# Layer-norm moment scratch in a hand-synchronised linear-attention and mixture-of-experts block kernel

A Trainium2 kernel in raw Bass, reviewed for correctness before it was run.

## The reference

~~~python
import numpy as np
import jax
import jax.numpy as jnp
def _softmax(x, axis=-1):
    return jax.nn.softmax(x, axis=axis)
def _gelu(x):
    return jax.nn.gelu(x, approximate=True)
def _silu(x):
    return jax.nn.silu(x)
def _sigmoid(x):
    return jax.nn.sigmoid(x)
def _layernorm(x, axis=-1, eps=1e-05):
    m = jnp.mean(x, axis=axis, keepdims=True)
    v = jnp.var(x, axis=axis, keepdims=True)
    return (x - m) / jnp.sqrt(v + eps)
def _scatter_add(tgt, idx, src, axis=0):
    return tgt.at[idx].add(src)
def _segment_sum(src, seg, n):
    return jax.ops.segment_sum(src, seg, n)
kernel_name = 'mk_seq_preln_d1_jaxref_r8_93ebb0'
def setup_inputs(seed: int=0):
    np.random.seed(seed)
    _w = jnp.asarray
    def _L0_attn_setup():
        import jax, jax.numpy as jnp
        import numpy as np
        from jax import lax
        N_EMBD = 128
        N_HEAD = 16
        HEAD_DIM = N_EMBD // N_HEAD
        EPS = 1e-06
        B, T = (4, 256)
        def _feature_map(x):
            return jax.nn.elu(x) + 1.0
        key = jax.random.key(seed)
        ks = jax.random.split(key, 5)
        scale = 1.0 / np.sqrt(N_EMBD)
        return {'x': jax.random.normal(ks[0], (B, T, N_EMBD), jnp.float32), 'W_attn': jax.random.normal(ks[1], (N_EMBD, 3 * N_EMBD), jnp.float32) * scale, 'b_attn': jax.random.normal(ks[2], (3 * N_EMBD,), jnp.float32) * 0.01, 'W_proj': jax.random.normal(ks[3], (N_EMBD, N_EMBD), jnp.float32) * scale, 'b_proj': jax.random.normal(ks[4], (N_EMBD,), jnp.float32) * 0.01}
    _L0_attn_in = _L0_attn_setup()
    def _L0_ffn_setup():
        import jax, jax.numpy as jnp
        import numpy as np
        B, S, D = (4, 256, 128)
        EXP = 4
        H = EXP * D
        E = 8
        TOP_K = 2
        key = jax.random.key(seed)
        ks = jax.random.split(key, 8)
        scale1 = 1.0 / np.sqrt(D)
        scale2 = 1.0 / np.sqrt(H)
        x = jax.random.normal(ks[0], (B, S, D), dtype=jnp.float32)
        W1 = jax.random.uniform(ks[1], (E, D, H), jnp.float32, -scale1, scale1)
        b1 = jax.random.uniform(ks[2], (E, H), jnp.float32, -scale1, scale1)
        W2 = jax.random.uniform(ks[3], (E, H, D), jnp.float32, -scale2, scale2)
        b2 = jax.random.uniform(ks[4], (E, D), jnp.float32, -scale2, scale2)
        Wr = jax.random.uniform(ks[5], (D, E), jnp.float32, -scale1, scale1)
        br = jax.random.uniform(ks[6], (E,), jnp.float32, -scale1, scale1)
        return {'input_emb': x, 'W1': W1, 'b1': b1, 'W2': W2, 'b2': b2, 'Wr': Wr, 'br': br}
    _L0_ffn_in = _L0_ffn_setup()
    _d = {'L0_attn_x': _L0_attn_in['x'], 'L0_attn_W_attn': _L0_attn_in['W_attn'], 'L0_attn_b_attn': _L0_attn_in['b_attn'], 'L0_attn_W_proj': _L0_attn_in['W_proj'], 'L0_attn_b_proj': _L0_attn_in['b_proj'], 'L0_ffn_W1': _L0_ffn_in['W1'], 'L0_ffn_b1': _L0_ffn_in['b1'], 'L0_ffn_W2': _L0_ffn_in['W2'], 'L0_ffn_b2': _L0_ffn_in['b2'], 'L0_ffn_Wr': _L0_ffn_in['Wr'], 'L0_ffn_br': _L0_ffn_in['br']}
    _x0 = _d['L0_attn_x']
    _d['L0_attn_x'] = jax.random.normal(jax.random.fold_in(jax.random.key(seed), 1), (16, 256, 128), dtype=_x0.dtype)
    del _x0
    return _d
def reference(L0_attn_x, L0_attn_W_attn, L0_attn_b_attn, L0_attn_W_proj, L0_attn_b_proj, L0_ffn_W1, L0_ffn_b1, L0_ffn_W2, L0_ffn_b2, L0_ffn_Wr, L0_ffn_br):
    def _L0_attn_ref(x, W_attn, b_attn, W_proj, b_proj):
        import jax, jax.numpy as jnp
        import numpy as np
        from jax import lax
        N_EMBD = 128
        N_HEAD = 16
        HEAD_DIM = N_EMBD // N_HEAD
        EPS = 1e-06
        B, T = (4, 256)
        def _feature_map(x):
            return jax.nn.elu(x) + 1.0
        Bb, Tt, C = x.shape
        qkv = x @ W_attn + b_attn
        q, k, v = jnp.split(qkv, 3, axis=-1)
        def to_heads(t):
            return t.reshape(Bb, Tt, N_HEAD, HEAD_DIM).transpose(1, 0, 2, 3)
        q = _feature_map(to_heads(q))
        k = _feature_map(to_heads(k))
        v = to_heads(v)
        def step(carry, inp):
            kv, ksum = carry
            qt, kt, vt = inp
            kv = kv + kt[..., :, None] * vt[..., None, :]
            ksum = ksum + kt
            num = jnp.einsum('bhi,bhij->bhj', qt, kv)
            den = jnp.einsum('bhi,bhi->bh', qt, ksum)[..., None] + EPS
            return ((kv, ksum), num / den)
        init = (jnp.zeros((Bb, N_HEAD, HEAD_DIM, HEAD_DIM), x.dtype), jnp.zeros((Bb, N_HEAD, HEAD_DIM), x.dtype))
        _, y = lax.scan(step, init, (q, k, v))
        y = y.transpose(1, 0, 2, 3).reshape(Bb, Tt, C)
        return y @ W_proj + b_proj
    def _L0_ffn_ref(input_emb, W1, b1, W2, b2, Wr, br):
        import jax, jax.numpy as jnp
        import numpy as np
        B, S, D = (4, 256, 128)
        EXP = 4
        H = EXP * D
        E = 8
        TOP_K = 2
        logits = jnp.einsum('bsd,de->bse', input_emb, Wr) + br
        route_w = jax.nn.softmax(logits, axis=-1)
        _, topk_idx = jax.lax.top_k(route_w, TOP_K)
        mask = jax.nn.one_hot(topk_idx, E, dtype=route_w.dtype).sum(-2)
        routed = route_w * mask
        routed = routed / routed.sum(axis=-1, keepdims=True)
        h = jax.nn.relu(jnp.einsum('bsd,edh->ebsh', input_emb, W1) + b1[:, None, None, :])
        expert_out = jnp.einsum('ebsh,ehd->ebsd', h, W2) + b2[:, None, None, :]
        return jnp.einsum('bse,ebsd->bsd', routed, expert_out)
    x = L0_attn_x
    x = x + _L0_attn_ref(_layernorm(x, axis=-1), L0_attn_W_attn, L0_attn_b_attn, L0_attn_W_proj, L0_attn_b_proj)
    x = x + _L0_ffn_ref(_layernorm(x, axis=-1), L0_ffn_W1, L0_ffn_b1, L0_ffn_W2, L0_ffn_b2, L0_ffn_Wr, L0_ffn_br)
    return x
_drawn_inputs = setup_inputs
def setup_inputs(seed=0):
    import zlib
    import numpy as np
    out = dict(_drawn_inputs(seed))
    spreads = {}
    factors = {'L0_attn_b_attn': 3.594, 'L0_attn_b_proj': 3.761, 'L0_ffn_b1': 3.826, 'L0_ffn_b2': 3.225}
    for name, (base, spread) in spreads.items():
        noise = np.random.default_rng([zlib.crc32(name.encode()), seed]).standard_normal(out[name].shape)
        drawn = base * np.exp(spread * noise) if base else spread * noise
        out[name] = jnp.asarray(drawn.astype(out[name].dtype))
    for name, factor in factors.items():
        out[name] = (out[name] * factor).astype(out[name].dtype)
    return out
~~~

## The kernel before

This version failed with a data race:

~~~text
RaceCondition: Single-core race (core 0)
WRITE(lnt) without proper synchronization with prior op READ(lnt) which is DVE instruction #37, but this WRITE is only synchronized with DVE instructions through #36.
Prior Instruction I-994 : DVE TensorScalarPtr wait:S[chain]>=2 out=[dt.float32@lnt_set+96:[[192, 128], [1, 32]]] in=[dt.float32@lnt_set:[[192, 128], [1, 32]], 0.5] op0=AluOpType.mult reverse0=False op1=AluOpType.bypass reverse1=False apply_transpose=False is_tensor_scalar_addr=False is_scalar_tensor_tensor=False is_tensor_tensor_scan=False negate_second_output=False 
Current Instruction I-995 : DVE TensorScalarPtr out=[dt.float32@lnt_set:[[192, 128], [1, 32]]] in=[dt.float32@lnt_set+64:[[192, 128], [1, 32]], 0.0078125, dt.float32@lnt_set+160:[[192, 128], [1, 32]]] op0=AluOpType.mult reverse0=False op1=AluOpType.add reverse1=False apply_transpose=False is_tensor_scalar_addr=False is_scalar_tensor_tensor=True is_tensor_tensor_scan=False negate_second_output=False  update:S[chain]++1
~~~

~~~python
from contextlib import ExitStack
import concourse.bass as bass
from concourse import mybir
F32 = mybir.dt.float32
F16 = mybir.dt.float16
BF16 = mybir.dt.bfloat16
I32 = mybir.dt.int32
ALU = mybir.AluOpType
ACT = mybir.ActivationFunctionType
AX = mybir.AxisListType
def block_kernel(nc, x_d, wqkv_d, bqkv_d, wproj_d, bproj_d, w1_d, b1_d, w2_d, b2_d, wr_d, br_d, out_d):
    P = 128
    SEQS, T, D = x_d.shape
    NT = SEQS * T // P
    U = SEQS
    TPU = T // P
    H, DH = 16, D // 16
    E, _, HID = w1_d.shape
    HC = HID // P
    DV = DH + 1
    KV = DV * DH
    LN_EPS, DEN_EPS = 1e-5, 1e-6
    LOADS = 4
    TPL = NT // LOADS
    assert TPU == 2 and D == P and U % 2 == 0
    HEADS = [(0, 6), (6, 11), (11, 16)]
    X_SCALE = 2.0 ** 11
    W_TOP = 2.0 ** 9
    H_TOP = 2.0 ** 14
    TOK = 512
    NB = NT * P // TOK
    SUB = TOK // P
    xv = x_d.rearrange("s (a p) d -> p (s a) d", p=P)
    ov = out_d.rearrange("s (a p) d -> p (s a) d", p=P)
    with ExitStack() as ctx:
        def sb(name, shape, dt=F32):
            return ctx.enter_context(nc.sbuf_tensor(name, shape, dt))
        def sem(name):
            return ctx.enter_context(nc.semaphore(name))
        ps = ctx.enter_context(nc.psum_tensor("ps", [P, 8, 512], F32))
        x = sb("x", [P, NT, D])
        wqkv = sb("wqkv", [P, 3 * D])
        bqkv = sb("bqkv", [P, 3 * D])
        wproj = sb("wproj", [P, D])
        bproj = sb("bproj", [P, D])
        wr = sb("wr", [P, E])
        br = sb("br", [P, E])
        w1h = sb("w1h", [P, E, HID], F16)
        w1l = sb("w1l", [P, E, HID], F16)
        w2h = sb("w2h", [P, E, HC, D], F16)
        w2l = sb("w2l", [P, E, HC, D], F16)
        wf = sb("wf", [P, 2, E * HID])
        b1r = sb("b1r", [E * HC, P])
        b1T = sb("b1T", [P, E * HC])
        b1s = sb("b1s", [P, E * HC])
        b2p = sb("b2p", [3, E, D], BF16)
        ones3 = sb("ones3", [3, P], BF16)
        ident = sb("ident", [P, P])
        tri = sb("tri", [P, P])
        ones = sb("ones", [P, P])
        neghalf = sb("neghalf", [P, NT])
        iota_i = sb("iota_i", [P, E], I32)
        iota = sb("iota", [P, E])
        st = sb("st", [P, NT, 6])
        lnt = sb("lnt", [P, 6, NT])
        rstd = sb("rstd", [P, 2, NT])
        xn_s = sb("xn_s", [P, 2, TPU, D])
        xT_s = sb("xT_s", [P, 2, T])
        work = sb("work", [P, 2 * H * KV])
        qk = sb("qk", [P, NT, 2 * D])
        vaug = sb("vaug", [P, NT, H, DV])
        kv_s = sb("kv_s", [P, 2, TPU, H, KV])
        nd = sb("nd", [P, NT, H * DV])
        rd = sb("rd", [P, NT, H])
        lg = sb("lg", [P, NT, E])
        r8 = sb("r8", [P, 5, NT, E])
        r1 = sb("r1", [P, 8, NT])
        routed = sb("routed", [P, NT, E])
        b2hml = sb("b2hml", [1, 3, E * D], BF16)
        sc = sb("sc", [P, 24])
        ndf = nd[:, :, :].rearrange("p t n -> p (t n)")
        xTh = ndf[:, 0:NT * P // 2].bitcast(F16)
        xTl = ndf[:, NT * P // 2:NT * P].bitcast(F16)
        b2r = ndf[0:1, 0:E * D]
        b2s = ndf[0:1, E * D:2 * E * D]
        b2f = ndf[0:1, 2 * E * D:3 * E * D]
        te = work[:, 0:4 * T * 2].rearrange("p (w a t d) -> p w a t d", w=2, a=2, t=TPU)
        t_s, e_s = te[:, 0], te[:, 1]
        m_s = work[:, :].rearrange("p (a n) -> p a n", a=2)
        h32 = qk[:, 0:16, :].rearrange("p (b c n) d -> p b c (n d)", b=2, c=HC)
        hh = vaug[:, 0:15, :, :].rearrange("p t h d -> p (t h d)")[:, 0:2048].bitcast(F16).rearrange(
            "p (b c n) -> p b c n", b=2, c=HC)
        hl = vaug[:, 15:31, :, :].rearrange("p t h d -> p (t h d)")[:, 0:2048].bitcast(F16).rearrange(
            "p (b c n) -> p b c n", b=2, c=HC)
        x_in = [sem(f"x_in{g}") for g in range(LOADS)]
        wq_in = sem("wq_in")
        w1_in = sem("w1_in")
        w2_in = sem("w2_in")
        small_in = [sem(f"small_in{g}") for g in range(7)]
        const_done = sem("const_done")
        chain = sem("chain")
        pchain = sem("pchain")
        achain = sem("achain")
        stats_done = sem("stats_done")
        rstd_done = sem("rstd_done")
        bn_done = sem("bn_done")
        norm_done = sem("norm_done")
        xT_done = sem("xT_done")
        xT_out = sem("xT_out")
        qkv_done = sem("qkv_done")
        qkv_free = sem("qkv_free")
        t_done = sem("t_done")
        relu_done = sem("relu_done")
        exp_done = sem("exp_done")
        phi_done = sem("phi_done")
        kv_done = sem("kv_done")
        pfx_done = sem("pfx_done")
        m_done = sem("m_done")
        red_done = sem("red_done")
        xb_done = sem("xb_done")
        y_done = sem("y_done")
        yT_done = sem("yT_done")
        yT_out = sem("yT_out")
        proj_done = sem("proj_done")
        x2_done = sem("x2_done")
        var2_done = sem("var2_done")
        norm2_done = sem("norm2_done")
        x2T_done = sem("x2T_done")
        x2T_out = sem("x2T_out")
        xh_done = sem("xh_done")
        xl_done = sem("xl_done")
        lg_done = sem("lg_done")
        lgs_done = sem("lgs_done")
        gap_done = sem("gap_done")
        gexp_done = sem("gexp_done")
        routed_done = sem("routed_done")
        b1T_done = sem("b1T_done")
        b1T_out = sem("b1T_out")
        wabs_done = sem("wabs_done")
        wmax_done = sem("wmax_done")
        wall_done = sem("wall_done")
        scale_done = sem("scale_done")
        whi_done = sem("whi_done")
        wlo_done = sem("wlo_done")
        b2_done = sem("b2_done")
        b2_in = sem("b2_in")
        up_done = sem("up_done")
        relu1_done = sem("relu1_done")
        hi_done = sem("hi_done")
        lo_done = sem("lo_done")
        down_done = sem("down_done")
        acc_done = sem("acc_done")
        out_done = sem("out_done")
        block = ctx.enter_context(nc.Block())
        def units(eng, body, first, end):
            with eng.Fori(first // 2, end // 2) as it:
                for par in range(2):
                    body(it * 2 + par, par)
        def tiles(t, u):
            return t[:, bass.ds(u * TPU, TPU)]
        @block.sync
        def _(sp):
            for g in range(LOADS):
                sp.dma_start(x[:, g * TPL:(g + 1) * TPL, :], xv[:, g * TPL:(g + 1) * TPL, :]).then_inc(x_in[g], 16)
            sp.dma_start(wf[:, 0, :].rearrange("p (e h) -> p e h", e=E), w1_d.rearrange("e d h -> d e h")).then_inc(w1_in, 16)
            sp.dma_start(wf[:, 1, :].rearrange("p (e c d) -> p e c d", e=E, c=HC),
                         w2_d.rearrange("e (c p) d -> p e c d", p=P)).then_inc(w2_in, 16)
            sp.wait_ge(b2_done, 1)
            for r in range(3):
                sp.dma_start(b2p[r:r + 1, :, :].rearrange("p e d -> p (e d)"), b2hml[0:1, r, :]).then_inc(b2_in, 16)
            for b in range(NB):
                sp.wait_ge(acc_done, (b + 1) * E * SUB + 2 * SUB)
                sp.dma_start(ov[:, b * SUB:(b + 1) * SUB, :], x[:, b * SUB:(b + 1) * SUB, :]).then_inc(out_done, 16)
            sp.wait_ge(out_done, 16 * NB)
        @block.gpsimd
        def _(pool):
            nc.gpsimd.memset(ident[:], 0.0).then_inc(pchain, 1)
            nc.gpsimd.memset(ones[:], 1.0).then_inc(pchain, 1)
            nc.gpsimd.memset(ones3[:], 1.0).then_inc(const_done, 1)
            nc.gpsimd.memset(neghalf[:], -0.5).then_inc(const_done, 1)
            nc.gpsimd.memset(vaug[:, :, :, DH:DV], 1.0).then_inc(const_done, 1)
            nc.gpsimd.iota(iota_i[:], [[1, E]], base=0, channel_multiplier=0).then_inc(pchain, 1)
            pool.wait_ge(pchain, 3)
            nc.gpsimd.affine_select(out=ident[:], in_=ident[:], compare_op=ALU.not_equal, fill=1.0, base=0,
                                    pattern=[[-1, P]], channel_multiplier=1).then_inc(const_done, 1)
            nc.gpsimd.affine_select(out=tri[:], in_=ones[:], compare_op=ALU.is_ge, fill=0.0, base=0,
                                    pattern=[[1, P]], channel_multiplier=-1).then_inc(const_done, 1)
            nc.gpsimd.tensor_copy(iota[:], iota_i[:]).then_inc(const_done, 1)
            pool.wait_ge(const_done, 6)
            pool.wait_ge(stats_done, 1)
            nc.gpsimd.tensor_tensor(rstd[:, 0, :], lnt[:, 4, :], neghalf[:], ALU.pow).then_inc(rstd_done, 1)
            def kv_products(u, par):
                pool.wait_ge(phi_done, u + 1)
                pool.wait_ge(pfx_done, u * 2 + 2)
                for a in range(TPU):
                    k = qk[:, bass.ds(u * TPU + a, 1), D:2 * D].rearrange("p a (h i) -> p (a h) i", i=DH)
                    v = vaug[:, bass.ds(u * TPU + a, 1), :, :].rearrange("p a h j -> p (a h) j")
                    nc.gpsimd.tensor_tensor(kv_s[:, par, a].rearrange("p h (j i) -> p h j i", j=DV),
                                            k.unsqueeze(2).broadcast_to([P, H, DV, DH]),
                                            v.unsqueeze(3).broadcast_to([P, H, DV, DH]), ALU.mult).then_inc(kv_done, 1)
            units(pool, kv_products, 0, U // 2)
            pool.wait_ge(wmax_done, 3)
            nc.gpsimd.partition_all_reduce(sc[:, 4:7], sc[:, 0:3], P, bass.bass_isa.ReduceOp.max).then_inc(wall_done, 1)
            units(pool, kv_products, U // 2, U)
            pool.wait_ge(small_in[1], 16)
            for g in range(LOADS):
                xg = x[:, g * TPL:(g + 1) * TPL, :]
                nc.gpsimd.tensor_tensor(xg, xg, bproj[:, :].unsqueeze(1).broadcast_to([P, TPL, D]), ALU.add).then_inc(xb_done, 1)
            pool.wait_ge(var2_done, 1)
            nc.gpsimd.tensor_tensor(rstd[:, 1, :], lnt[:, 4, :], neghalf[:], ALU.pow).then_inc(rstd_done, 1)
        @block.scalar
        def _(act):
            act.dma_start(wqkv[:, :], wqkv_d).then_inc(wq_in, 16)
            act.dma_start(bqkv[:, :], bqkv_d.partition_broadcast(P)).then_inc(small_in[0], 16)
            act.dma_start(bproj[:, :], bproj_d.partition_broadcast(P)).then_inc(small_in[1], 16)
            act.dma_start(wproj[:, :], wproj_d).then_inc(small_in[2], 16)
            act.dma_start(wr[:, :], wr_d).then_inc(small_in[3], 16)
            act.dma_start(br[:, :], br_d.partition_broadcast(P)).then_inc(small_in[4], 16)
            act.dma_start(b1r[:, :], b1_d.rearrange("e (c p) -> (e c) p", p=P)).then_inc(small_in[5], 16)
            act.dma_start(b2r, b2_d.rearrange("e d -> (e d)").unsqueeze(0)).then_inc(small_in[6], 16)
            act.wait_ge(b1T_done, 1)
            nc.scalar.activation(b1T[:, :], ps[:, 6, 0:E * HC], ACT.Copy).then_inc(b1T_out, 1)
            act.wait_ge(b1T_out, 1)
            def copy_xT(u, par):
                act.wait_ge(xT_done, u + 1)
                nc.scalar.activation(xT_s[:, par, :], ps[:, par, 0:T], ACT.Copy).then_inc(xT_out, 1)
            copy_xT(0, 0)
            copy_xT(1, 1)
            def features(it, last):
                for par in range(2):
                    u = it * 2 + par
                    act.wait_ge(t_done, u + 1)
                    nc.scalar.activation(e_s[:, par], t_s[:, par], ACT.Relu, scale=-1.0).then_inc(relu_done, 1)
                    act.wait_ge(relu_done, u + 1)
                    nc.scalar.activation(e_s[:, par], e_s[:, par], ACT.Exp, scale=-1.0).then_inc(exp_done, 1)
                if not last:
                    for par in range(2):
                        copy_xT(it * 2 + par + 2, par)
            with act.Fori(0, U // 2 - 1) as it:
                features(it, False)
            features(U // 2 - 1, True)
            act.wait_ge(w1_in, 16)
            nc.scalar.activation(w1h[:].rearrange("p e h -> p (e h)").bitcast(BF16), wf[:, 0], ACT.Abs).then_inc(wabs_done, 1)
            act.wait_ge(w2_in, 16)
            nc.scalar.activation(w2h[:].rearrange("p e c d -> p (e c d)").bitcast(BF16), wf[:, 1], ACT.Abs).then_inc(wabs_done, 1)
            nc.scalar.activation(b1s[:], b1T[:], ACT.Abs).then_inc(wabs_done, 1)
            act.wait_ge(scale_done, 1)
            nc.scalar.activation(w1h[:].rearrange("p e h -> p (e h)"), wf[:, 0], ACT.Copy, scale=sc[:, 12:13]).then_inc(whi_done, 1)
            nc.scalar.activation(w2h[:].rearrange("p e c d -> p (e c d)"), wf[:, 1], ACT.Copy, scale=sc[:, 13:14]).then_inc(whi_done, 1)
            nc.scalar.activation(b1s[:], b1T[:], ACT.Copy, scale=sc[:, 17:18]).then_inc(achain, 1)
            def copy_yT(u, par):
                act.wait_ge(yT_done, u + 1)
                act.wait_ge(proj_done, u + 1)
                nc.scalar.activation(xT_s[:, par, :], ps[:, par, 0:T], ACT.Copy).then_inc(yT_out, 1)
            units(act, copy_yT, 0, U)
            def copy_x2T(u, par):
                act.wait_ge(x2T_done, u + 1)
                act.wait_ge(lg_done, u + 1)
                act.wait_ge(xl_done, u + 1)
                nc.scalar.activation(xT_s[:, par, :], ps[:, 4 + par, 0:T], ACT.Copy).then_inc(x2T_out, 1)
                nc.scalar.activation(xTh[:, bass.ds(u * T, T)], ps[:, 4 + par, 0:T], ACT.Copy, scale=X_SCALE).then_inc(xh_done, 1)
            units(act, copy_x2T, 0, U)
            act.wait_ge(gap_done, 1)
            nc.scalar.activation(r1[:, 4, :], r1[:, 3, :], ACT.Exp).then_inc(gexp_done, 1)
            act.wait_ge(achain, 1)
            def hidden(b, e):
                for c in range(HC):
                    n = b * (E * HC) + (e * HC + c)
                    act.wait_ge(up_done, n + 1)
                    act.wait_ge(lo_done, n + 1)
                    nc.scalar.activation(h32[:, e % 2, c], ps[:, c, :], ACT.Relu, bias=b1s[:, e * HC + c:e * HC + c + 1],
                                         scale=sc[:, 18:19]).then_inc(relu1_done, 1)
                    act.wait_ge(relu1_done, n + HC + 1)
                    act.wait_ge(down_done, b * E + (e + 1))
                    nc.scalar.activation(hh[:, e % 2, c], h32[:, e % 2, c], ACT.Copy).then_inc(hi_done, 1)
            with act.Fori(0, NB) as b:
                for e in range(E):
                    hidden(b, e)
        @block.vector
        def _(dve):
            count = {"chain": 0}
            def link(ins):
                count["chain"] += 1
                ins.then_inc(chain, 1)
                dve.wait_ge(chain, count["chain"])
            for s, n in ((qkv_free, 4), (pfx_done, 2), (m_done, 2), (red_done, 2), (proj_done, 2), (lg_done, 2),
                         (xl_done, 2), (x2_done, 2), (lgs_done, 2), (relu1_done, HC), (lo_done, 2 * HC), (down_done, 2),
                         (acc_done, 2 * SUB)):
                dve.sem_inc(s, n)
            for g in range(LOADS):
                dve.wait_ge(x_in[g], 16)
                with dve.Fori(0, TPL // 4) as i:
                    for j in range(4):
                        t = i * 4 + (j + g * TPL)
                        nc.vector.bn_stats(st[:, bass.ds(t, 1), :].rearrange("p a s -> p (a s)"),
                                           x[:, bass.ds(t, 1), :].rearrange("p a d -> p (a d)")).then_inc(bn_done, 1)
            dve.wait_ge(bn_done, NT)
            def moments():
                me, qe, mo, qo = (st[:, :, c] for c in (1, 2, 4, 5))
                nc.vector.tensor_tensor(lnt[:, 0, :], me, mo, ALU.add)
                link(nc.vector.tensor_tensor(lnt[:, 1, :], me, mo, ALU.subtract))
                nc.vector.tensor_tensor(lnt[:, 2, :], qe, qo, ALU.add)
                link(nc.vector.scalar_tensor_tensor(out=lnt[:, 5, :], in0=lnt[:, 1, :], scalar=0.25, in1=lnt[:, 1, :],
                                                    op0=ALU.mult, op1=ALU.mult))
                nc.vector.tensor_scalar(lnt[:, 3, :], lnt[:, 0, :], 0.5, None, ALU.mult)
                link(nc.vector.scalar_tensor_tensor(out=lnt[:, 0, :], in0=lnt[:, 2, :], scalar=1.0 / D, in1=lnt[:, 5, :],
                                                    op0=ALU.mult, op1=ALU.add))
                return nc.vector.tensor_scalar(lnt[:, 4, :], lnt[:, 0, :], LN_EPS, None, ALU.add)
            moments().then_inc(stats_done, 1)
            dve.wait_ge(stats_done, 1)
            dve.wait_ge(rstd_done, 1)
            def norm(u, par, which, done):
                for a in range(TPU):
                    t = u * TPU + a
                    ins = nc.vector.tensor_scalar(xn_s[:, par, a], x[:, bass.ds(t, 1), :].rearrange("p a d -> p (a d)"),
                                                  lnt[:, 3, bass.ds(t, 1)], rstd[:, which, bass.ds(t, 1)],
                                                  ALU.subtract, ALU.mult)
                ins.then_inc(done, 1)
            norm(0, 0, 0, norm_done)
            norm(1, 1, 0, norm_done)
            dve.wait_ge(small_in[0], 16)
            dve.wait_ge(const_done, 6)
            def project_in(it, last):
                for par in range(2):
                    u = it * 2 + par
                    pq = ps[:, 2 + 2 * par:4 + 2 * par, :]
                    dve.wait_ge(qkv_done, u + 1)
                    nc.vector.tensor_tensor(t_s[:, par], pq[:, :, 0:2 * D],
                                            bqkv[:, 0:2 * D].unsqueeze(1).broadcast_to([P, TPU, 2 * D]),
                                            ALU.add).then_inc(t_done, 1)
                    nc.vector.tensor_tensor(tiles(vaug, u)[:, :, :, 0:DH],
                                            pq[:, :, 2 * D:3 * D].rearrange("p a (h j) -> p a h j", j=DH),
                                            bqkv[:, 2 * D:3 * D].rearrange("p (h j) -> p h j", j=DH).unsqueeze(1)
                                            .broadcast_to([P, TPU, H, DH]), ALU.add).then_inc(qkv_free, 2)
                if not last:
                    for par in range(2):
                        norm(it * 2 + par + 2, par, 0, norm_done)
                for par in range(2):
                    u = it * 2 + par
                    dve.wait_ge(exp_done, u + 1)
                    nc.vector.scalar_tensor_tensor(out=tiles(qk, u), in0=t_s[:, par], scalar=0.0, in1=e_s[:, par],
                                                   op0=ALU.max, op1=ALU.add).then_inc(phi_done, 1)
            with dve.Fori(0, U // 2 - 1) as it:
                project_in(it, False)
            project_in(U // 2 - 1, True)
            for n, w in enumerate((w1h[:].rearrange("p e h -> p (e h)").bitcast(BF16),
                                   w2h[:].rearrange("p e c d -> p (e c d)").bitcast(BF16), b1s[:])):
                dve.wait_ge(wabs_done, n + 1)
                nc.vector.tensor_reduce(sc[:, n:n + 1], w, AX.X, ALU.max).then_inc(wmax_done, 1)
            dve.wait_ge(wall_done, 1)
            i32 = lambda a, b: sc[:, a:b].bitcast(I32)
            EXPONENT = 0x7F800000
            link(nc.vector.tensor_scalar(sc[:, 8:10], sc[:, 4:6], 1e-18, None, ALU.max))
            link(nc.vector.tensor_scalar(i32(10, 12), i32(8, 10), EXPONENT, None, ALU.bitwise_and))
            link(nc.vector.reciprocal(sc[:, 8:10], sc[:, 10:12]))
            link(nc.vector.tensor_scalar(sc[:, 12:14], sc[:, 8:10], W_TOP, None, ALU.mult))
            link(nc.vector.scalar_tensor_tensor(out=sc[:, 14:15], in0=sc[:, 10:11], scalar=2.0 * D, in1=sc[:, 6:7],
                                                op0=ALU.mult, op1=ALU.add))
            link(nc.vector.tensor_scalar(i32(15, 16), i32(14, 15), EXPONENT, None, ALU.bitwise_and))
            link(nc.vector.reciprocal(sc[:, 16:17], sc[:, 15:16]))
            link(nc.vector.tensor_scalar(sc[:, 17:18], sc[:, 16:17], H_TOP, None, ALU.mult))
            nc.vector.scalar_tensor_tensor(out=sc[:, 18:19], in0=sc[:, 17:18], scalar=1.0 / (W_TOP * X_SCALE),
                                           in1=sc[:, 10:11], op0=ALU.mult, op1=ALU.mult)
            link(nc.vector.tensor_tensor(sc[:, 19:20], sc[:, 17:18], sc[:, 13:14], ALU.mult))
            nc.vector.reciprocal(sc[:, 20:21], sc[:, 19:20]).then_inc(scale_done, 1)
            dve.wait_ge(small_in[6], 16)
            link(nc.vector.tensor_scalar(b2s, b2r, sc[0:1, 19:20], None, ALU.mult))
            link(nc.vector.tensor_copy(b2hml[:, 0], b2s))
            link(nc.vector.tensor_tensor(b2f, b2s, b2hml[:, 0], ALU.subtract))
            link(nc.vector.tensor_copy(b2hml[:, 1], b2f))
            nc.vector.tensor_tensor(b2hml[:, 2], b2f, b2hml[:, 1], ALU.subtract).then_inc(b2_done, 1)
            dve.wait_ge(b2_done, 1)
            def attend(u, par):
                for a in range(TPU):
                    t = u * TPU + a
                    dve.wait_ge(pfx_done, t + 3)
                    dve.wait_ge(red_done, t + 1)
                    q = qk[:, bass.ds(t, 1), 0:D].rearrange("p a (h i) -> p (a h) i", i=DH)
                    for g, (h0, h1) in enumerate(HEADS):
                        n = h1 - h0
                        ins = nc.vector.tensor_tensor(
                            m_s[:, a, h0 * KV:h1 * KV].rearrange("p (h j i) -> p h j i", j=DV, i=DH),
                            ps[:, 3 * a + g, 0:n * KV].rearrange("p (h j i) -> p h j i", j=DV, i=DH),
                            q[:, h0:h1, :].unsqueeze(2).broadcast_to([P, n, DV, DH]), ALU.mult)
                    ins.then_inc(m_done, 1)
                for a in range(TPU):
                    t = u * TPU + a
                    dve.wait_ge(m_done, t + 3)
                    nc.vector.tensor_reduce(nd[:, bass.ds(t, 1), :].rearrange("p a n -> p (a n)"),
                                            m_s[:, a].rearrange("p (n i) -> p n i", i=DH), AX.X, ALU.add).then_inc(red_done, 1)
            units(dve, attend, 0, U)
            dve.wait_ge(red_done, NT + 2)
            ndv = nd[:, :, :].rearrange("p t (h j) -> p t h j", j=DV)
            link(nc.vector.tensor_scalar(rd[:, :, :], ndv[:, :, :, DH], DEN_EPS, None, ALU.add))
            link(nc.vector.reciprocal(rd[:, :, :], rd[:, :, :]))
            dve.wait_ge(xb_done, LOADS)
            def quotient(u, par):
                nc.vector.tensor_tensor(xn_s[:, par].rearrange("p a (h j) -> p a h j", j=DH),
                                        tiles(ndv, u)[:, :, :, 0:DH],
                                        tiles(rd, u).unsqueeze(3).broadcast_to([P, TPU, H, DH]), ALU.mult).then_inc(y_done, 1)
            quotient(0, 0)
            quotient(1, 1)
            def residual(it, last):
                for par in range(2):
                    u = it * 2 + par
                    dve.wait_ge(proj_done, u + 3)
                    nc.vector.tensor_tensor(tiles(x, u), ps[:, 2 + par, 0:T].rearrange("p (a d) -> p a d", a=TPU), tiles(x, u),
                                            ALU.add).then_inc(x2_done, 1)
                if not last:
                    for par in range(2):
                        quotient(it * 2 + par + 2, par)
                for par in range(2):
                    u = it * 2 + par
                    dve.wait_ge(x2_done, u + 3)
                    for a in range(TPU):
                        nc.vector.bn_stats(st[:, bass.ds(u * TPU + a, 1), :].rearrange("p a s -> p (a s)"),
                                           x[:, bass.ds(u * TPU + a, 1), :].rearrange("p a d -> p (a d)")).then_inc(bn_done, 1)
            with dve.Fori(0, U // 2 - 1) as it:
                residual(it, False)
            residual(U // 2 - 1, True)
            dve.wait_ge(bn_done, 2 * NT)
            moments().then_inc(var2_done, 1)
            dve.wait_ge(var2_done, 1)
            dve.wait_ge(rstd_done, 2)
            norm(0, 0, 1, norm2_done)
            norm(1, 1, 1, norm2_done)
            dve.wait_ge(small_in[4], 16)
            def route(it, last):
                for par in range(2):
                    u = it * 2 + par
                    dve.wait_ge(x2T_out, u + 1)
                    dve.wait_ge(xh_done, u + 1)
                    nc.vector.scalar_tensor_tensor(out=xTl[:, bass.ds(u * T, T)], in0=xT_s[:, par], scalar=X_SCALE,
                                                   in1=xTh[:, bass.ds(u * T, T)], op0=ALU.mult,
                                                   op1=ALU.subtract).then_inc(xl_done, 1)
                if not last:
                    for par in range(2):
                        norm(it * 2 + par + 2, par, 1, norm2_done)
                for par in range(2):
                    u = it * 2 + par
                    dve.wait_ge(lg_done, u + 3)
                    nc.vector.tensor_tensor(tiles(lg, u), ps[:, 6 + par, 0:TPU * E].rearrange("p (a e) -> p a e", a=TPU),
                                            br[:, :].unsqueeze(1).broadcast_to([P, TPU, E]), ALU.add).then_inc(lgs_done, 1)
            with dve.Fori(0, U // 2 - 1) as it:
                route(it, False)
            route(U // 2 - 1, True)
            dve.wait_ge(lgs_done, U + 2)
            over_e = lambda a: a.unsqueeze(2).broadcast_to([P, NT, E])
            iota_t = iota[:, :].unsqueeze(1).broadcast_to([P, NT, E])
            def top(values, best, where, scratch, onehot):
                link(nc.vector.tensor_reduce(best, values, AX.X, ALU.max))
                link(nc.vector.tensor_tensor(scratch, values, over_e(best), ALU.is_equal))
                link(nc.vector.scalar_tensor_tensor(out=onehot, in0=iota_t, scalar=-float(E), in1=scratch,
                                                    op0=ALU.add, op1=ALU.mult))
                link(nc.vector.tensor_reduce(where, onehot, AX.X, ALU.min))
                link(nc.vector.tensor_scalar(where, where, float(E), None, ALU.add))
                link(nc.vector.tensor_tensor(onehot, iota_t, over_e(where), ALU.is_equal))
            top(lg[:, :, :], r1[:, 0, :], r1[:, 5, :], r8[:, 0], r8[:, 1])
            link(nc.vector.tensor_scalar(r8[:, 0], r8[:, 1], -1.0, 1.0, ALU.mult, ALU.add))
            link(nc.vector.tensor_tensor(r8[:, 2], lg[:, :, :], r8[:, 0], ALU.mult))
            link(nc.vector.scalar_tensor_tensor(out=r8[:, 2], in0=r8[:, 1], scalar=-3.4e38, in1=r8[:, 2],
                                                op0=ALU.mult, op1=ALU.add))
            top(r8[:, 2], r1[:, 1, :], r1[:, 6, :], r8[:, 0], r8[:, 3])
            nc.vector.tensor_tensor(r1[:, 3, :], r1[:, 1, :], r1[:, 0, :], ALU.subtract).then_inc(gap_done, 1)
            dve.wait_ge(gexp_done, 1)
            link(nc.vector.tensor_scalar(r1[:, 2, :], r1[:, 4, :], 1.0, None, ALU.add))
            link(nc.vector.reciprocal(r1[:, 7, :], r1[:, 2, :]))
            link(nc.vector.tensor_scalar(r1[:, 2, :], r1[:, 7, :], sc[:, 20:21], None, ALU.mult))
            link(nc.vector.tensor_tensor(r1[:, 7, :], r1[:, 2, :], r1[:, 4, :], ALU.mult))
            link(nc.vector.tensor_tensor(r8[:, 1], r8[:, 1], over_e(r1[:, 2, :]), ALU.mult))
            link(nc.vector.tensor_tensor(r8[:, 3], r8[:, 3], over_e(r1[:, 7, :]), ALU.mult))
            link(nc.vector.tensor_tensor(routed[:, :, :], r8[:, 1], r8[:, 3], ALU.add))
            for w, (hi, lo) in enumerate(((w1h[:].rearrange("p e h -> p (e h)"), w1l[:].rearrange("p e h -> p (e h)")),
                                          (w2h[:].rearrange("p e c d -> p (e c d)"), w2l[:].rearrange("p e c d -> p (e c d)")))):
                dve.wait_ge(whi_done, w + 1)
                nc.vector.scalar_tensor_tensor(out=lo, in0=wf[:, w], scalar=sc[:, 12 + w:13 + w], in1=hi,
                                               op0=ALU.mult, op1=ALU.subtract).then_inc(wlo_done, 1)
            def low(b, e):
                for c in range(HC):
                    n = b * (E * HC) + (e * HC + c)
                    dve.wait_ge(hi_done, n + 1)
                    dve.wait_ge(down_done, b * E + (e + 1))
                    nc.vector.tensor_tensor(hl[:, e % 2, c], h32[:, e % 2, c], hh[:, e % 2, c], ALU.subtract).then_inc(lo_done, 1)
            def gate(b, e):
                dve.wait_ge(down_done, b * E + (e + 3))
                for s in range(SUB):
                    t = b * SUB + s
                    dve.wait_ge(acc_done, (b * E + (e + 1)) * SUB + (s + 1))
                    xt = x[:, bass.ds(t, 1), :].rearrange("p a d -> p (a d)")
                    nc.vector.scalar_tensor_tensor(out=xt, in0=ps[:, 4 + e % 2, s * P:(s + 1) * P],
                                                   scalar=routed[:, bass.ds(t, 1), e], in1=xt,
                                                   op0=ALU.mult, op1=ALU.add).then_inc(acc_done, 1)
            with dve.Fori(0, NB) as b:
                for e in range(E):
                    low(b, e)
                    if e >= 1:
                        gate(b, e - 1)
                gate(b, E - 1)
        @block.tensor
        def _(pe):
            pe.wait_ge(const_done, 6)
            pe.wait_ge(small_in[5], 16)
            nc.tensor.transpose(ps[:, 6, 0:E * HC], b1r[:, :], ident[0:E * HC, 0:E * HC]).then_inc(b1T_done, 1)
            def turn(bank, par, done):
                for a in range(TPU):
                    ins = nc.tensor.transpose(ps[:, bank, a * P:(a + 1) * P], xn_s[:, par, a], ident[:, :])
                ins.then_inc(done, 1)
            def turn_x(u, par):
                pe.wait_ge(norm_done, u + 1)
                turn(par, par, xT_done)
            turn_x(0, 0)
            turn_x(1, 1)
            pe.wait_ge(wq_in, 16)
            def qkv(it, last):
                for par in range(2):
                    u = it * 2 + par
                    pe.wait_ge(xT_out, u + 1)
                    pe.wait_ge(qkv_free, u * 2 + 2)
                    for a in range(TPU):
                        ins = nc.tensor.matmul(ps[:, 2 + 2 * par + a, 0:3 * D], xT_s[:, par, a * P:(a + 1) * P], wqkv[:, :],
                                               start=True, stop=True)
                    ins.then_inc(qkv_done, 1)
                if not last:
                    for par in range(2):
                        turn_x(it * 2 + par + 2, par)
            with pe.Fori(0, U // 2 - 1) as it:
                qkv(it, False)
            qkv(U // 2 - 1, True)
            pe.wait_ge(qkv_free, 2 * U + 4)
            def prefix(u, par):
                for a in range(TPU):
                    pe.wait_ge(kv_done, u * TPU + (a + 1))
                    pe.wait_ge(m_done, u * TPU + (a + 1))
                    for g, (h0, h1) in enumerate(HEADS):
                        o = ps[:, 3 * a + g, 0:(h1 - h0) * KV]
                        kv = [kv_s[:, par, b, h0:h1, :].rearrange("p h n -> p (h n)") for b in range(TPU)]
                        if a == 1:
                            nc.tensor.matmul(o, ones[:, :], kv[0], start=True, stop=False)
                        ins = nc.tensor.matmul(o, tri[:, :], kv[a], start=(a == 0), stop=True)
                    ins.then_inc(pfx_done, 1)
            units(pe, prefix, 0, U)
            def turn_y(u, par):
                pe.wait_ge(y_done, u + 1)
                turn(par, par, yT_done)
            turn_y(0, 0)
            turn_y(1, 1)
            pe.wait_ge(small_in[2], 16)
            def proj(it, last):
                for par in range(2):
                    u = it * 2 + par
                    pe.wait_ge(yT_out, u + 1)
                    pe.wait_ge(x2_done, u + 1)
                    for a in range(TPU):
                        ins = nc.tensor.matmul(ps[:, 2 + par, a * P:(a + 1) * P], xT_s[:, par, a * P:(a + 1) * P], wproj[:, :],
                                               start=True, stop=True)
                    ins.then_inc(proj_done, 1)
                if not last:
                    for par in range(2):
                        turn_y(it * 2 + par + 2, par)
            with pe.Fori(0, U // 2 - 1) as it:
                proj(it, False)
            proj(U // 2 - 1, True)
            def turn_x2(u, par):
                pe.wait_ge(norm2_done, u + 1)
                turn(4 + par, par, x2T_done)
            turn_x2(0, 0)
            turn_x2(1, 1)
            pe.wait_ge(small_in[3], 16)
            def router(it, last):
                for par in range(2):
                    u = it * 2 + par
                    pe.wait_ge(x2T_out, u + 1)
                    pe.wait_ge(lgs_done, u + 1)
                    for a in range(TPU):
                        ins = nc.tensor.matmul(ps[:, 6 + par, a * E:(a + 1) * E], xT_s[:, par, a * P:(a + 1) * P], wr[:, :],
                                               start=True, stop=True)
                    ins.then_inc(lg_done, 1)
                if not last:
                    for par in range(2):
                        pe.wait_ge(xh_done, it * 2 + (par + 1))
                        turn_x2(it * 2 + par + 2, par)
            with pe.Fori(0, U // 2 - 1) as it:
                router(it, False)
            router(U // 2 - 1, True)
            pe.wait_ge(xl_done, U + 2)
            pe.wait_ge(wlo_done, 2)
            pe.wait_ge(b2_in, 16 * 3)
            def up(b, e):
                xh, xl = (v[:, bass.ds(b * TOK, TOK)] for v in (xTh, xTl))
                for c in range(HC):
                    n = b * (E * HC) + (e * HC + c)
                    pe.wait_ge(relu1_done, n + 1)
                    cs = slice(c * P, (c + 1) * P)
                    nc.tensor.matmul(ps[:, c, :], w1h[:, e, cs], xh, start=True, stop=False)
                    nc.tensor.matmul(ps[:, c, :], w1h[:, e, cs], xl, start=False, stop=False)
                    nc.tensor.matmul(ps[:, c, :], w1l[:, e, cs], xh, start=False, stop=True).then_inc(up_done, 1)
            def down(b, e):
                pe.wait_ge(acc_done, (b * E + (e + 1)) * SUB)
                pe.wait_ge(lo_done, (b * E + (e + 3)) * HC)
                for s in range(SUB):
                    o = ps[:, 4 + e % 2, s * P:(s + 1) * P]
                    tok = slice(s * P, (s + 1) * P)
                    nc.tensor.matmul(o, ones3[:, :], b2p[:, e, :], start=True, stop=False)
                    for c in range(HC):
                        nc.tensor.matmul(o, hh[:, e % 2, c, tok], w2h[:, e, c, :], start=False, stop=False)
                        nc.tensor.matmul(o, hh[:, e % 2, c, tok], w2l[:, e, c, :], start=False, stop=False)
                        ins = nc.tensor.matmul(o, hl[:, e % 2, c, tok], w2h[:, e, c, :], start=False, stop=(c == HC - 1))
                ins.then_inc(down_done, 1)
            with pe.Fori(0, NB) as b:
                up(b, 0)
                for e in range(E):
                    if e + 1 < E:
                        up(b, e + 1)
                    down(b, e)
_INS = ['L0_attn_x', 'L0_attn_W_attn', 'L0_attn_b_attn', 'L0_attn_W_proj', 'L0_attn_b_proj', 'L0_ffn_W1', 'L0_ffn_b1',
        'L0_ffn_W2', 'L0_ffn_b2', 'L0_ffn_Wr', 'L0_ffn_br']
def kernel(**inputs):
    import numpy as _np
    import concourse.bacc as _bacc
    from concourse import mybir as _mybir
    from concourse.bass_utils import run_bass_kernel_spmd as _run
    nc = _bacc.Bacc("TRN2", target_bir_lowering=False, num_devices=1)
    arrays, args = {}, []
    for name in _INS:
        a = _np.ascontiguousarray(inputs[name])
        arrays[f"in_{name}_dram"] = a
        args.append(nc.dram_tensor(f"in_{name}_dram", a.shape, _mybir.dt.from_np(a.dtype), kind="ExternalInput").ap())
    out = nc.dram_tensor("out_dram", inputs['L0_attn_x'].shape, F32, kind="ExternalOutput").ap()
    block_kernel(nc, *args, out)
    r = _run(nc, [arrays], core_ids=[0])
    return r.results[0]["out_dram"]
~~~

## The change

The kernel runs a pre-norm block, linear attention followed by a top-2 mixture of experts, in raw Bass with hand-placed semaphores on all five engines. This revision gives `lnt` a seventh row. `moments()` now puts the combined variance in row 6 instead of reusing row 0, which the mean computation still reads, so no instruction there overwrites an operand of the one before it. The arithmetic is unchanged.

~~~diff
--- before.py
+++ after.py
@@ -61,9 +61,9 @@
         neghalf = sb("neghalf", [P, NT])
         iota_i = sb("iota_i", [P, E], I32)
         iota = sb("iota", [P, E])
         st = sb("st", [P, NT, 6])
-        lnt = sb("lnt", [P, 6, NT])
+        lnt = sb("lnt", [P, 7, NT])
         rstd = sb("rstd", [P, 2, NT])
         xn_s = sb("xn_s", [P, 2, TPU, D])
         xT_s = sb("xT_s", [P, 2, T])
         work = sb("work", [P, 2 * H * KV])
@@ -302,11 +302,11 @@
                 nc.vector.tensor_tensor(lnt[:, 2, :], qe, qo, ALU.add)
                 link(nc.vector.scalar_tensor_tensor(out=lnt[:, 5, :], in0=lnt[:, 1, :], scalar=0.25, in1=lnt[:, 1, :],
                                                     op0=ALU.mult, op1=ALU.mult))
                 nc.vector.tensor_scalar(lnt[:, 3, :], lnt[:, 0, :], 0.5, None, ALU.mult)
-                link(nc.vector.scalar_tensor_tensor(out=lnt[:, 0, :], in0=lnt[:, 2, :], scalar=1.0 / D, in1=lnt[:, 5, :],
+                link(nc.vector.scalar_tensor_tensor(out=lnt[:, 6, :], in0=lnt[:, 2, :], scalar=1.0 / D, in1=lnt[:, 5, :],
                                                     op0=ALU.mult, op1=ALU.add))
-                return nc.vector.tensor_scalar(lnt[:, 4, :], lnt[:, 0, :], LN_EPS, None, ALU.add)
+                return nc.vector.tensor_scalar(lnt[:, 4, :], lnt[:, 6, :], LN_EPS, None, ALU.add)
             moments().then_inc(stats_done, 1)
             dve.wait_ge(stats_done, 1)
             dve.wait_ge(rstd_done, 1)
             def norm(u, par, which, done):
~~~

## The check

The check is the build for the chip, then a run in the instruction-level simulator with its race detector on. The run must end, and the outputs must be finite and agree with the reference within bounds. The ways it can end:

A. it passes
B. a data race: two accesses to the same memory (SBUF, PSUM or DRAM) that nothing orders, a PSUM bank conflict among them
C. a semaphore race: a wait that different increments can meet, or an increment or clear that is not ordered with a wait and can change what the wait sees
D. deadlock or hang: instructions wait on each other for ever, whether the build finds the cycle, the simulator stops, or the run times out
E. NaN or inf turns up in an output or on the way
F. wrong values: finite, but they differ from the reference by more than the check allows
G. a read of memory that was never written or still holds another tile's data, or an access out of bounds
H. the build refuses the kernel: no space, an operand or instruction that the hardware rules do not allow, or a check of the builder such as low-precision accumulation
I. the chip stops the program with an error

## The review, before the run

**Rule taken from the tool message.** The detector orders VectorE against itself only through a wait or an explicit drain. Instruction #38 was credited with DVE work "through #36", the instruction that raised `chain` to 2. The count is dynamic: 32 `bn_stats` plus five instructions makes #37. Program order alone therefore does not cover a write after a read on one engine.

**The edited function.**
- `lnt[:, 6, :]` has no earlier reader. Rows 2 and 5 are covered by the second `link`, and row 6 by the third before row 4 is formed.
- The second `moments()` follows `dve.wait_ge(bn_done, 2 * NT)`, which covers all earlier DVE reads of `lnt`. Pool's read of row 4 is covered by `rstd_done`.
- The variance formula is right: M2 sum over 128, plus a quarter of the squared mean difference.
- SBUF grows by 128 bytes to about 210,656 per partition, under about 212,800.

**Input projection loop, checked safe.**
- `xn_s[:, par]`: `norm(u+2)` follows `qkv_done`, which follows `xT_out` and the transposes.
- PSUM banks 0 and 1 are guarded by `xT_out`, and banks 2 to 5 by `qkv_free` (starts at 4, +2 per unit, wait `u * 2 + 2`).
- `e_s[:, par]`: ACT's next Relu waits `t_done`, which DVE posts after the earlier phi read.
- Initial `sem_inc` values are ordered before the other engines' increments.

**Input projection loop, doubtful: `t_s[:, par]`.** Each trip of `project_in` on DVE runs in this order:
1. The two `t_s` writes, each followed by its v add.
2. The norms for units u+2.
3. The two phi instructions, which read `in0=t_s[:, par]`.

The next trip writes `t_s[:, 0]` after only `dve.wait_ge(qkv_done, u + 1)`, here value 3.

Tracing `qkv_done` = 3 backwards:
- PE's unit 2 waited `xT_out` 3 and `qkv_free` 6, and PE had already waited `norm_done` 4 for the unit 3 transposes.
- That covers DVE through `norm(3)`, the last instruction before phi(0).
- ACT contributes only `t_done` 1 and 2, which are older.
- phi(0) signals `phi_done`, which only Pool waits on. Pool's `kv_done` reaches PE only in `prefix`, after every qkv unit.

No path returns phi(0)'s completion to DVE. The write of `work` in trip 1 is unordered with phi's read in trip 0. This is the same kind of hazard as the reported one, on another buffer. `attend` guards the matching reuse of `m_s` with `dve.wait_ge(red_done, t + 1)`; `project_in` has no such wait on `phi_done`. Nothing shown suggests that a `Fori` back edge drains the engine.

**A second fault further on: the Pool, PE and DVE handshake.**
- Pool runs `units(pool, kv_products, 0, U // 2)`, units 0 to 7, before the `partition_all_reduce` that posts `wall_done`.
- `kv_products(2)` waits `pfx_done` ≥ 6. The start value is 2, so four prefixes are needed, meaning `prefix(1)` must finish.
- `prefix(1)` waits `m_done` ≥ 3. The start value is 2, so one `attend` product is needed.
- DVE reaches `attend` only after `dve.wait_ge(wall_done, 1)`.

Pool, PE and DVE then wait on each other for ever. Relaxing the `pfx_done` wait by one unit would not help, because `kv_s` holds two units and eight are asked for. The previous version had this cycle too and still reported a race first, so the detector speaks before a stall does. The `t_s` reuse occurs in trip 1 of the projection loop, well before the stall.

**Other areas.**
- Instruction forms are those that already built.
- In `attend`, `gate`, `hidden` and `low`, reuse is ordered by `red_done`, `acc_done`, `lo_done` and `down_done`.
- The triangular prefix and the elu+1 identity are correct, so numerics are not the first risk.

**Least trust:** the reuse of `t_s` across trips of `project_in`, then the `wall_done` cycle.

Chances: A 1%, B 70%, C 2%, D 24%, E 0.5%, F 1%, G 0.5%, H 0.5%, I 0.5%.

Forecast: B

## The result

The version failed with a data race.

~~~text
RaceCondition: Single-core race (core 0)
WRITE(work) without proper synchronization with prior op READ(work) which is DVE instruction #52, but this WRITE is only synchronized with DVE instructions through #51.
Prior Instruction I-1124 : DVE TensorScalarPtr out=[dt.float32@qk_set:R[DVE_tmp_1122][[8192, 128], [1, 512]]] in=[dt.float32@work_set:[[2304, 128], [1, 512]], 0, dt.float32@work_set+1024:[[2304, 128], [1, 512]]] op0=AluOpType.max reverse0=False op1=AluOpType.add reverse1=False apply_transpose=False is_tensor_scalar_addr=False is_scalar_tensor_tensor=True is_tensor_tensor_scan=False negate_second_output=False  update:S[phi_done]++1
Current Instruction I-1016 : DVE TensorTensor wait:S[qkv_done]>=R[DVE_tmp_1013] out=[dt.float32@work_set:[[2304, 128], [1, 512]]] in=[dt.float32@ps_set+1024:[[4096, 128], [512, 2], [1, 256]], dt.float32@bqkv_set:[[384, 128], [0, 2], [1, 256]]] op=AluOpType.add  update:S[t_done]++1
~~~

## The repair

A later version passed the same check. Against the failing version:

~~~diff
--- before.py
+++ after.py
@@ -81,9 +81,8 @@
         ndf = nd[:, :, :].rearrange("p t n -> p (t n)")
         xTh = ndf[:, 0:NT * P // 2].bitcast(F16)
         xTl = ndf[:, NT * P // 2:NT * P].bitcast(F16)
-        b2r = ndf[0:1, 0:E * D]
-        b2s = ndf[0:1, E * D:2 * E * D]
-        b2f = ndf[0:1, 2 * E * D:3 * E * D]
+        kvf = kv_s[:, :, :, :, :].rearrange("p b a h n -> p (b a h n)")
+        b2r, b2s, b2f = (kvf[0:1, n * E * D:(n + 1) * E * D] for n in range(3))
         te = work[:, 0:4 * T * 2].rearrange("p (w a t d) -> p w a t d", w=2, a=2, t=TPU)
         t_s, e_s = te[:, 0], te[:, 1]
         m_s = work[:, :].rearrange("p (a n) -> p a n", a=2)
@@ -165,6 +164,8 @@
             sp.dma_start(wf[:, 0, :].rearrange("p (e h) -> p e h", e=E), w1_d.rearrange("e d h -> d e h")).then_inc(w1_in, 16)
             sp.dma_start(wf[:, 1, :].rearrange("p (e c d) -> p e c d", e=E, c=HC),
                          w2_d.rearrange("e (c p) d -> p e c d", p=P)).then_inc(w2_in, 16)
+            sp.wait_ge(pfx_done, NT + 2)
+            sp.dma_start(b2r, b2_d.rearrange("e d -> (e d)").unsqueeze(0)).then_inc(small_in[6], 16)
             sp.wait_ge(b2_done, 1)
             for r in range(3):
                 sp.dma_start(b2p[r:r + 1, :, :].rearrange("p e d -> p (e d)"), b2hml[0:1, r, :]).then_inc(b2_in, 16)
@@ -190,7 +191,7 @@
             pool.wait_ge(stats_done, 1)
             nc.gpsimd.tensor_tensor(rstd[:, 0, :], lnt[:, 4, :], neghalf[:], ALU.pow).then_inc(rstd_done, 1)
             def kv_products(u, par):
-                pool.wait_ge(phi_done, u + 1)
+                pool.wait_ge(phi_done, u + 3)
                 pool.wait_ge(pfx_done, u * 2 + 2)
                 for a in range(TPU):
                     k = qk[:, bass.ds(u * TPU + a, 1), D:2 * D].rearrange("p a (h i) -> p (a h) i", i=DH)
@@ -217,7 +218,6 @@
             act.dma_start(wr[:, :], wr_d).then_inc(small_in[3], 16)
             act.dma_start(br[:, :], br_d.partition_broadcast(P)).then_inc(small_in[4], 16)
             act.dma_start(b1r[:, :], b1_d.rearrange("e (c p) -> (e c) p", p=P)).then_inc(small_in[5], 16)
-            act.dma_start(b2r, b2_d.rearrange("e d -> (e d)").unsqueeze(0)).then_inc(small_in[6], 16)
             act.wait_ge(b1T_done, 1)
             nc.scalar.activation(b1T[:, :], ps[:, 6, 0:E * HC], ACT.Copy).then_inc(b1T_out, 1)
             act.wait_ge(b1T_out, 1)
@@ -283,7 +283,7 @@
                 count["chain"] += 1
                 ins.then_inc(chain, 1)
                 dve.wait_ge(chain, count["chain"])
-            for s, n in ((qkv_free, 4), (pfx_done, 2), (m_done, 2), (red_done, 2), (proj_done, 2), (lg_done, 2),
+            for s, n in ((qkv_free, 4), (phi_done, 2), (pfx_done, 2), (m_done, 2), (red_done, 2), (proj_done, 2), (lg_done, 2),
                          (xl_done, 2), (x2_done, 2), (lgs_done, 2), (relu1_done, HC), (lo_done, 2 * HC), (down_done, 2),
                          (acc_done, 2 * SUB)):
                 dve.sem_inc(s, n)
@@ -325,6 +325,7 @@
                     u = it * 2 + par
                     pq = ps[:, 2 + 2 * par:4 + 2 * par, :]
                     dve.wait_ge(qkv_done, u + 1)
+                    dve.wait_ge(phi_done, u + 1)
                     nc.vector.tensor_tensor(t_s[:, par], pq[:, :, 0:2 * D],
                                             bqkv[:, 0:2 * D].unsqueeze(1).broadcast_to([P, TPU, 2 * D]),
                                             ALU.add).then_inc(t_done, 1)
@@ -347,29 +348,6 @@
                                    w2h[:].rearrange("p e c d -> p (e c d)").bitcast(BF16), b1s[:])):
                 dve.wait_ge(wabs_done, n + 1)
                 nc.vector.tensor_reduce(sc[:, n:n + 1], w, AX.X, ALU.max).then_inc(wmax_done, 1)
-            dve.wait_ge(wall_done, 1)
-            i32 = lambda a, b: sc[:, a:b].bitcast(I32)
-            EXPONENT = 0x7F800000
-            link(nc.vector.tensor_scalar(sc[:, 8:10], sc[:, 4:6], 1e-18, None, ALU.max))
-            link(nc.vector.tensor_scalar(i32(10, 12), i32(8, 10), EXPONENT, None, ALU.bitwise_and))
-            link(nc.vector.reciprocal(sc[:, 8:10], sc[:, 10:12]))
-            link(nc.vector.tensor_scalar(sc[:, 12:14], sc[:, 8:10], W_TOP, None, ALU.mult))
-            link(nc.vector.scalar_tensor_tensor(out=sc[:, 14:15], in0=sc[:, 10:11], scalar=2.0 * D, in1=sc[:, 6:7],
-                                                op0=ALU.mult, op1=ALU.add))
-            link(nc.vector.tensor_scalar(i32(15, 16), i32(14, 15), EXPONENT, None, ALU.bitwise_and))
-            link(nc.vector.reciprocal(sc[:, 16:17], sc[:, 15:16]))
-            link(nc.vector.tensor_scalar(sc[:, 17:18], sc[:, 16:17], H_TOP, None, ALU.mult))
-            nc.vector.scalar_tensor_tensor(out=sc[:, 18:19], in0=sc[:, 17:18], scalar=1.0 / (W_TOP * X_SCALE),
-                                           in1=sc[:, 10:11], op0=ALU.mult, op1=ALU.mult)
-            link(nc.vector.tensor_tensor(sc[:, 19:20], sc[:, 17:18], sc[:, 13:14], ALU.mult))
-            nc.vector.reciprocal(sc[:, 20:21], sc[:, 19:20]).then_inc(scale_done, 1)
-            dve.wait_ge(small_in[6], 16)
-            link(nc.vector.tensor_scalar(b2s, b2r, sc[0:1, 19:20], None, ALU.mult))
-            link(nc.vector.tensor_copy(b2hml[:, 0], b2s))
-            link(nc.vector.tensor_tensor(b2f, b2s, b2hml[:, 0], ALU.subtract))
-            link(nc.vector.tensor_copy(b2hml[:, 1], b2f))
-            nc.vector.tensor_tensor(b2hml[:, 2], b2f, b2hml[:, 1], ALU.subtract).then_inc(b2_done, 1)
-            dve.wait_ge(b2_done, 1)
             def attend(u, par):
                 for a in range(TPU):
                     t = u * TPU + a
@@ -388,7 +366,24 @@
                     dve.wait_ge(m_done, t + 3)
                     nc.vector.tensor_reduce(nd[:, bass.ds(t, 1), :].rearrange("p a n -> p (a n)"),
                                             m_s[:, a].rearrange("p (n i) -> p n i", i=DH), AX.X, ALU.add).then_inc(red_done, 1)
+            dve.wait_ge(phi_done, U + 2)
             units(dve, attend, 0, U)
+            dve.wait_ge(wall_done, 1)
+            i32 = lambda a, b: sc[:, a:b].bitcast(I32)
+            EXPONENT = 0x7F800000
+            link(nc.vector.tensor_scalar(sc[:, 8:10], sc[:, 4:6], 1e-18, None, ALU.max))
+            link(nc.vector.tensor_scalar(i32(10, 12), i32(8, 10), EXPONENT, None, ALU.bitwise_and))
+            link(nc.vector.reciprocal(sc[:, 8:10], sc[:, 10:12]))
+            link(nc.vector.tensor_scalar(sc[:, 12:14], sc[:, 8:10], W_TOP, None, ALU.mult))
+            link(nc.vector.scalar_tensor_tensor(out=sc[:, 14:15], in0=sc[:, 10:11], scalar=2.0 * D, in1=sc[:, 6:7],
+                                                op0=ALU.mult, op1=ALU.add))
+            link(nc.vector.tensor_scalar(i32(15, 16), i32(14, 15), EXPONENT, None, ALU.bitwise_and))
+            link(nc.vector.reciprocal(sc[:, 16:17], sc[:, 15:16]))
+            link(nc.vector.tensor_scalar(sc[:, 17:18], sc[:, 16:17], H_TOP, None, ALU.mult))
+            nc.vector.scalar_tensor_tensor(out=sc[:, 18:19], in0=sc[:, 17:18], scalar=1.0 / (W_TOP * X_SCALE),
+                                           in1=sc[:, 10:11], op0=ALU.mult, op1=ALU.mult)
+            link(nc.vector.tensor_tensor(sc[:, 19:20], sc[:, 17:18], sc[:, 13:14], ALU.mult))
+            nc.vector.reciprocal(sc[:, 20:21], sc[:, 19:20]).then_inc(scale_done, 1)
             dve.wait_ge(red_done, NT + 2)
             ndv = nd[:, :, :].rearrange("p t (h j) -> p t h j", j=DV)
             link(nc.vector.tensor_scalar(rd[:, :, :], ndv[:, :, :, DH], DEN_EPS, None, ALU.add))
@@ -421,6 +416,13 @@
             dve.wait_ge(bn_done, 2 * NT)
             moments().then_inc(var2_done, 1)
             dve.wait_ge(var2_done, 1)
+            dve.wait_ge(small_in[6], 16)
+            link(nc.vector.tensor_scalar(b2s, b2r, sc[0:1, 19:20], None, ALU.mult))
+            link(nc.vector.tensor_copy(b2hml[:, 0], b2s))
+            link(nc.vector.tensor_tensor(b2f, b2s, b2hml[:, 0], ALU.subtract))
+            link(nc.vector.tensor_copy(b2hml[:, 1], b2f))
+            nc.vector.tensor_tensor(b2hml[:, 2], b2f, b2hml[:, 1], ALU.subtract).then_inc(b2_done, 1)
+            dve.wait_ge(b2_done, 1)
             dve.wait_ge(rstd_done, 2)
             norm(0, 0, 1, norm2_done)
             norm(1, 1, 1, norm2_done)
~~~

## Which parts matter

Each of these was run through the same check:

- only the part of the repair at lines 84 to 86 (from `b2r = ndf[0:1, 0:E * D]`) of the failing version: failed with a data race ("RaceCondition: Single-core race (core 0) / WRITE(kv_s) without proper synchronization with prior op WRITE(kv_s) that updates small_in6 to 16, but this WRITE only waited on small_in6 >= 0. The prior op is SDMA packets on HWDGE queue of Activation (qActDynamicHW) engines 0 (#7 on engine 0). / Prior Instruction I-292 : ACT DMACopy out=[dt.float32@kv_s_set:[[4608, 1], [1, 1024]]] in=[dt.float32@in_L0_ffn_b2_dram_set:[[1024, 1], [1, 1024]]] queue=qActDynamicHW mode=Copy oob_is_err=True cce_op=AluOpType.bypass single_packet=False ant_dge_precooked=True  update")
- only the part of the repair at lines 286 to 328 (from `for s, n in ((qkv_free, 4), (pfx_done, 2), (m_done, 2), (red_done, 2),`) of the failing version: read memory that it had not written, or went out of bounds ("RuntimeError: Attempt to read data for sbuf tensor qk (id: 35) accessed memory that's uninitialized")
- the repair without its part at lines 84 to 86 (from `b2r = ndf[0:1, 0:E * D]`) of the failing version: failed with a data race ("RaceCondition: Single-core race (core 0) / READ(nd) without proper synchronization with prior op WRITE(nd) that updates small_in6 to 16, but this READ only waited on small_in6 >= 0. The prior op is SDMA packets on HWDGE queue of SP (qSPDynamicHW) engines 0 (#5 on engine 0). / Prior Instruction I-59 :  SP DMACopy wait:S[pfx_done]>=34 out=[dt.float32@nd_set:[[4608, 1], [1, 1024]]] in=[dt.float32@in_L0_ffn_b2_dram_set:[[1024, 1], [1, 1024]]] queue=qSPDynamicHW mode=Copy oob_is_err=True cce_op=AluOpType.bypass single_packet=False ant_dge_precooked=True  upda")
- the repair without its part at lines 168 to 193 (from `sp.wait_ge(b2_done, 1)`) of the failing version: read memory that it had not written, or went out of bounds ("RuntimeError: Attempt to read data for sbuf tensor qk (id: 35) accessed memory that's uninitialized")
- the repair without its part at lines 220 to 220 (from `act.dma_start(b2r, b2_d.rearrange("e d -> (e d)").unsqueeze(0)).then_i`) of the failing version: failed with a data race ("RaceCondition: Single-core race (core 0) / WRITE(kv_s) without proper synchronization with prior op WRITE(kv_s) that updates small_in6 to 16, but this WRITE only waited on small_in6 >= 0. The prior op is SDMA packets on HWDGE queue of Activation (qActDynamicHW) engines 0 (#7 on engine 0). / Prior Instruction I-298 : ACT DMACopy out=[dt.float32@kv_s_set:[[4608, 1], [1, 1024]]] in=[dt.float32@in_L0_ffn_b2_dram_set:[[1024, 1], [1, 1024]]] queue=qActDynamicHW mode=Copy oob_is_err=True cce_op=AluOpType.bypass single_packet=False ant_dge_precooked=True  update")
- the repair without its part at lines 350 to 372 (from `dve.wait_ge(wall_done, 1)`) of the failing version: deadlocked ("DeadlockException: Deadlock detected! / simulate(): machine quiescent with 32 timeline(s) still parked — deadlock: /   core 0 I-1162: parked on SemWait { wait: SyncWait { sync_type: semaphore, id: 155, ant_name: Some("wall_done"), wait_mode: sem_ge_imm, wait_value: Some(1), wait_reg: None }, receive_overhead_ns: 7 }")

## Why

**The fault.** `work` holds `t_s` and `e_s`. In `project_in`, DVE writes `t_s[:, par]` and later reads it in phi (`in0=t_s[:, par]`, `then_inc(phi_done, 1)`). The next trip writes the same half after only `dve.wait_ge(qkv_done, u + 1)`. Before that write nothing tells DVE that phi has finished: only Pool waits on `phi_done`, and Pool's `kv_done` reaches PE only in `prefix`, after every qkv unit.

**The numbers.**
- DVE instructions 1 to 32 are `bn_stats`, 33 to 39 are `moments()`, and 40 to 43 are norm(0) and norm(1).
- Trip 0 of `project_in` then issues four adds (44 to 47), the norms for units 2 and 3 (48 to 51), phi(0) as 52 and phi(1) as 53.
- The next write to columns 0 to 511 of `work` is the first add of trip 1, u = 2, which waits for `qkv_done` 3.
- PE raises that after `turn_x(3)`, which waited for `norm_done` 4, raised by instruction 51.

So the ordering reaches 51 and the read is 52, as the message says. Its operands, `work_set` and `work_set+1024`, are `t_s[:, 0]` and `e_s[:, 0]`.

The edit to `lnt` did its job: the old race is gone. This hazard was already in the earlier version, behind the first one.

**What removes this race.** Three edits belong together:
- the seed `(phi_done, 2)`;
- `dve.wait_ge(phi_done, u + 1)` before the `t_s` write, so unit 2 waits for 3, which is 2 plus phi(0);
- Pool's `pool.wait_ge(phi_done, u + 3)`, which allows for the seed.

This is a cure: it orders the write after the read. The seed and wait alone failed with an uninitialised read of `qk`, because Pool's old `u + 1` was met by the seed. The repair without lines 168 to 193, which hold Pool's edit and SP's new b2 load, failed the same way. The three edits by themselves were not run.

**A second, separate fault.** On DVE, `dve.wait_ge(wall_done, 1)` stands before `attend`. On Pool, the reduce that raises `wall_done` stands after units 0 to 7 of `kv_products`.
- Pool at unit 2 needs `pfx_done` 6, which is 2 plus four prefixes.
- PE's third prefix needs `m_done` 3, which is 2 plus one product from `attend`.

Pool waits for PE, PE for DVE, and DVE for Pool. The repair without lines 350 to 372 got past the `t_s` race and deadlocked, parked on `wall_done`. Moving the scale block after `attend` breaks the cycle.

That move brings the other edits:
- The b2 scaling needs `sc`, so it now runs after `attend` has filled `nd`. Its staging therefore moves to `kv_s`. Without lines 84 to 86 the run reported a race on `nd`.
- The load goes to SP after `pfx_done` reaches NT + 2 = 34, when PE has finished with `kv_s`. Keeping ACT's old load gave a race on `kv_s`.
- By reading, `dve.wait_ge(phi_done, U + 2)` replaces an ordering that `wall_done` used to give: Pool's reduce waits for DVE reductions issued after the last phi. Leaving it out was not run.

None of these orders the reported write after the reported read; the `U + 2` wait guards `work` against a later write, the one in `attend`.

**Not settled.** No run isolates the `phi_done` wait from its seed, and no run shows why the b2 split was placed after the second `moments()` rather than earlier.

## On a chip

What is shown does not settle whether the overwrite would do harm. The Trainium skill's page "VectorE: DVE Perf Modes" says that Vector's pipeline drain does not make a same-engine read after write safe, and that one intervening DVE operation removed the staleness it measured; here phi(1) lies between the read and the write, and the hazard is a write after a read, which that page does not measure. The `wall_done` cycle, by the code, would stall a chip as well.

## The review in hindsight

The review was right on letter and place. The deciding step was to take the detector's rule from the earlier message (ordering between two VectorE instructions must come through a wait or an explicit drain) and apply it to buffers outside the edited function. It traced `qkv_done` = 3 back through PE to `norm_done` 4 and found that this covers DVE "through `norm(3)`, the last instruction before phi(0)". That is the #51 and #52 of the tool message.

It also checked who waits on `phi_done`, found only Pool, and compared `project_in` with `attend`, which does wait on `red_done`.

The second fault it named, the `wall_done` cycle, was borne out by the run without lines 350 to 372. It put the race first because trip 1 of the projection loop comes well before that stall, which the result confirmed. No real flaw is shown.

## What to carry to other kernels

When a race detector reports a write after a read on one engine, look for the same pattern in every scratch buffer reused across loop trips, since fixing the first report may only uncover the next. For each reuse, trace the write's wait back to the last instruction it covers and check that the old reader is among them. When a semaphore is given a starting value, recheck every other wait on it and shift those that stand for finished work: here an unshifted consumer read memory not yet written. When a block is moved to break a wait cycle, recheck the buffers it stages in, because one that was free at the old place may be live at the new one.
